# A change to a kernel

A Trainium2 kernel in raw Bass. Each change is traced through the code before it is run; then its result is given, and at the end why.

## The inputs

The reference program's inputs, by name, type and shape:

~~~text
L0_attn_x: float32 [1, 2048, 128]
L0_attn_W1: float32 [128, 512]
L0_attn_b1: float32 [512]
L0_attn_W2: float32 [128, 128]
L0_attn_b2: float32 [128]
L0_attn_gamma: float32 [128]
L0_attn_beta: float32 [128]
L0_ffn_w_gate: float32 [352, 128]
L0_ffn_w_up: float32 [352, 128]
L0_ffn_w_down: float32 [128, 352]
~~~

## The kernel

This version passes the check below.

~~~python
from contextlib import ExitStack
import concourse.bass as bass
from concourse import mybir
F32 = mybir.dt.float32
BF16 = mybir.dt.bfloat16
U32 = mybir.dt.uint32
ALU = mybir.AluOpType
ACT = mybir.ActivationFunctionType
AX_X = mybir.AxisListType.X
P = 128
EPS = 1e-5
BLOCK = 16
FP4_MAX = 6.0
SCALE_MIN = 1e-12
JUST_BELOW = 1.0 - 2.0 ** -22
UP = 2.0 ** 8
EXPONENT = 0x7F800000
MAGIC = (22 << 23) | 0x400000
MAGIC_MIN = 1.5 * 2.0 ** 22 * UP
Q_TERMS = (0, 0, 1, 1, 0, 2)
K_TERMS = (0, 1, 0, 1, 2, 0)
WIDTHS = (256,) * 6 + (128,) * 4
class Count:
    def __init__(self):
        self.n = 0
    def next(self):
        self.n += 1
        return self.n
def build(nc, x, W1, b1, W2, b2, gamma, beta, w_gate, w_up, w_down, out):
    _, S, D = x.shape
    FF = w_gate.shape[0]
    HD = 8
    CH = 512
    NCH = S // CH
    KT = S // P
    TPC = CH // P
    SLOTS = 8
    M = 4
    FEAT = 3
    PARTS = 5
    TERMS = len(Q_TERMS)
    RING = 3
    SB = 3
    LAG = 2
    WARM_UP = 6
    KEEP_WARM = {"xqT": 22, "gate": 2, "hqT": 17, "down": 1}
    FT = [(0, P), (P, P), (2 * P, FF - 2 * P)]
    NBF = FF // BLOCK
    NBD = D // BLOCK
    assert D == P and len(FT) == 3 and sum(WIDTHS) == S
    x_v = x[0].rearrange("(t p) d -> p t d", p=P)
    out_v = out[0].rearrange("(t p) d -> p t d", p=P)
    Q0 = [sum(WIDTHS[:c]) for c in range(len(WIDTHS))]
    STEPS = [(c, g, i) for c, w in enumerate(WIDTHS) for g in range(M * w // CH) for i in range(KT)]
    BEGIN = [STEPS.index((c, 0, 0)) for c in range(len(WIDTHS))] + [len(STEPS)]
    M_ORDER = (0, 2, 1, 3)
    def ms(c, g):
        per = CH // WIDTHS[c]
        return M_ORDER[g * per:(g + 1) * per]
    def group(c, g, a):
        some = ms(c, g)
        return [(m, b) for m in some[a * len(some) // 2:(a + 1) * len(some) // 2] for b in range(2)]
    AV = [6 + c % 2 for c in range(len(WIDTHS))]
    def spare_bank(at):
        return 13 - AV[STEPS[at - LAG][0]] if at >= LAG else 7
    PREP_AT = {2: ("k", 1280), 5: ("v", 2), 7: ("k", 1792), 9: ("v", 3), 11: ("u", 0), 13: ("q", 256),
               15: ("u", 1), 17: ("q", 512), 19: ("u", 2), 21: ("q", 1024), 23: ("u", 3), 25: ("q", 1536),
               27: ("w2", 0), 29: ("gate", 0), 31: ("up", 0), 33: ("down", 0)}
    TAIL = KT - 1
    WIDE, DENSE = KT - 6, KT - 2
    EVEN = {"y": 3, "xqT": 7, "gate": 9, "up": 11, "hqT": 15, "down": 17}
    ODD = {"y": 18, "xqT": 22, "gate": 24, "up": 26, "hqT": 30, "down": 31}
    TILE_AT = {t: (BEGIN[t // 2 + 1], ODD if t % 2 else EVEN) for t in range(WIDE)}
    for t in range(WIDE, DENSE):
        TILE_AT[t] = (BEGIN[WIDE // 2 + 1] + LAG + 12 * (t - WIDE),
                      {"y": 0, "xqT": 4, "gate": 5, "up": 7, "hqT": 10, "down": 11})
    TILE_AT[DENSE] = (BEGIN[-2] + LAG, {"y": 1, "xqT": 5, "gate": 6, "up": 8, "hqT": 12})
    JOB_AT = {at: (kind, i, None) for at, (kind, i) in PREP_AT.items()}
    for t, (base, offsets) in TILE_AT.items():
        JOB_AT |= {base + d: (kind, 0, t) for kind, d in offsets.items()}
    JOBS = [JOB_AT[at] for at in sorted(JOB_AT)]
    JOB_BANK = [spare_bank(at) for at in sorted(JOB_AT)]
    job_no = {job: k for k, job in enumerate(JOBS)}
    ACT_JOBS = [k for k, (kind, i, tile) in enumerate(JOBS)
                if kind in ("k", "q", "v", "u") or (kind == "gate" and tile is not None)]
    VEC_JOBS = [k for k in range(len(JOBS)) if k not in ACT_JOBS]
    def chunk_of(tile):
        return max(c for c in range(len(WIDTHS)) if Q0[c] <= tile * P)
    UNITS = [("k", 0, 256), ("q", 0, 256), ("k", 256, 512), ("k", 768, 512), ("k", 1280, 512), ("k", 1792, 256),
             ("q", 256, 256), ("q", 512, 512), ("q", 1024, 512), ("q", 1536, 512)]
    unit_no = {unit[:2]: n for n, unit in enumerate(UNITS)}
    with ExitStack() as ctx:
        def sb(name, shape, dt=F32):
            return ctx.enter_context(nc.sbuf_tensor(name, shape, dt))
        def sem(name):
            return ctx.enter_context(nc.semaphore(name))
        ps = ctx.enter_context(nc.psum_tensor("ps", [P, 8, CH], F32))
        ident = sb("ident", [P, P])
        mean_mat = sb("mean_mat", [P, P])
        ones_row = sb("ones_row", [1, P])
        minus_half = sb("minus_half", [P, 1])
        eps_col = sb("eps_col", [P, 1])
        zeros = sb("zeros", [P, CH], BF16)
        table_probe = sb("table_probe", [P, 1])
        x_sb = sb("x_sb", [P, KT, D])
        w1_sb = sb("w1_sb", [D, 4 * D])
        w1_qk = sb("w1_qk", [D, 2, D])
        b1_col = sb("b1_col", [P, 3])
        BV = 3 * 32
        b1v_rows = sb("b1v_rows", [BV, D])
        b1v_resid = sb("b1v_resid", [BV, D])
        b1v_parts = sb("b1v_parts", [BV, 3, D], BF16)
        ones_bf16 = sb("ones_bf16", [BV, P], BF16)
        w2_sb = sb("w2_sb", [D, D])
        b2_row = sb("b2_row", [1, D])
        gamma_col = sb("gamma_col", [P, 1])
        beta_col = sb("beta_col", [P, 1])
        beta_mat = sb("beta_mat", [P, P])
        w2_gamma = sb("w2_gamma", [D, D])
        w2_centred = sb("w2_centred", [D, D])
        y_bias = sb("y_bias", [P, D])
        wgate_n = sb("wgate_n", [P, 3, D])
        wup_n = sb("wup_n", [P, 3, D])
        wdown_n = sb("wdown_n", [P, FF])
        wgate_t = sb("wgate_t", [D, FF])
        wup_t = sb("wup_t", [D, FF])
        wdown_t = sb("wdown_t", [P, 3, D])
        xT = sb("xT", [D, S])
        feat = sb("feat", [P, FEAT, CH])
        parts = sb("parts", [P, PARTS, 3, CH], BF16)
        uT = sb("uT", [P, S])
        v_sb = sb("v_sb", [P, 2, TPC * D])
        v_pad = sb("v_pad", [P, KT, M, D])
        k_stack = sb("k_stack", [P, SLOTS, S], BF16)
        q_stack = sb("q_stack", [P, SLOTS, S], BF16)
        attn = sb("attn", [P, RING, 2, 2, CH])
        zu = sb("zu", [P, CH])
        class Rows:
            def __init__(self, buffers):
                (self.stats, self.mv, self.ve, self.rstd, self.amax, self.scale, self.rscale, self.x1p,
                 self.x1, self.xn, self.magic, self.gate, self.hqT, self.x2) = buffers
        shapes = {"stats": [P, 6], "mv": [P, 3, 2], "ve": [P, 1], "rstd": [P, 3], "amax": [P, NBF],
                  "scale": [P, NBF], "rscale": [P, NBF], "x1p": [P, D], "x1": [P, D],
                  "xn": [P, FF], "magic": [P, FF], "gate": [P, FF], "hqT": [P, 3, P], "x2": [P, D]}
        ROWS = [Rows([sb(f"{name}_{k}", shape) for name, shape in shapes.items()]) for k in "ab"]
        TAIL_ROWS = ROWS[TAIL % 2]
        xqT = sb("xqT", [D, 2, P])
        TAIL_Z, TAIL_Y, TAIL_XQT, TAIL_GATE, TAIL_UP, TAIL_DOWN = 6, 5, 6, 0, 1, 6
        TAIL_HQT, BEFORE_TAIL_DOWN = (4, 0, 5), 4
        x_loaded = [sem(f"x_loaded{n}") for n in range(5)]
        zeros_ready, ident_ready, consts_ready = sem("zeros_ready"), sem("ident_ready"), sem("consts_ready")
        b1_rows_loaded, b1_permuted, b1_made = sem("b1_rows_loaded"), sem("b1_permuted"), sem("b1_made")
        b1_ready = sem("b1_ready")
        b1v_loaded, b1v_ready = sem("b1v_loaded"), sem("b1v_ready")
        w1_kq_loaded, w1_uv_loaded, w1_k_ready = sem("w1_kq_loaded"), sem("w1_uv_loaded"), sem("w1_k_ready")
        w1_q_ready, w_loaded = sem("w1_q_ready"), sem("w_loaded")
        head_mm, head_act = sem("head_mm"), sem("head_act")
        split_done = sem("split_done")
        stack_zeroed, v_zeroed_early, v_zeroed, v_padded = (sem("stack_zeroed"), sem("v_zeroed_early"), sem("v_zeroed"),
                                                            sem("v_padded"))
        stacked = [sem(f"stacked{n}") for n in range(len(UNITS))]
        stacked_by_pool = [sem(f"stacked_by_pool{n}") for n in range(3)]
        scores_ready, attn_ready = sem("scores_ready"), sem("attn_ready")
        av_done, av_taken = sem("av_done"), sem("av_taken")
        job_made, job_by_act, job_by_vec = sem("job_made"), sem("job_by_act"), sem("job_by_vec")
        w2_ready, wq_ready = sem("w2_ready"), sem("wq_ready")
        vec_order, pool_order = sem("vec_order"), sem("pool_order")
        var_ready, rstd_ready = sem("var_ready"), sem("rstd_ready")
        xq_ready, hq_ready = sem("xq_ready"), sem("hq_ready")
        before_tail_down, tail_z, tail_y = sem("before_tail_down"), sem("tail_z"), sem("tail_y")
        tail_xqT, tail_xqT_copied = sem("tail_xqT"), sem("tail_xqT_copied")
        tail_gate, tail_silu, tail_up = sem("tail_gate"), sem("tail_silu"), sem("tail_up")
        tail_hqT, tail_hqT_by_act, tail_hqT_by_vec = sem("tail_hqT"), sem("tail_hqT_by_act"), sem("tail_hqT_by_vec")
        tail_x1, tail_down = sem("tail_x1"), sem("tail_down")
        x2_ready, out_written = sem("x2_ready"), [sem(f"out_written{k}") for k in "ab"]
        HEAD = [("xT", 0, 256, 0), ("k", 0, 256, 1), ("q", 0, 256, 2), ("xT", 256, 512, 3), ("xT", 768, 512, 4),
                ("k", 256, 512, 5), ("xT", 1280, 512, 7), ("xT", 1792, 256, 0), ("v", 0, 512, 6),
                ("k", 768, 512, 7), ("v", 512, 512, 6)]
        B1U_BANK = 2
        head_last = {job[3]: n for n, job in enumerate(HEAD)}
        head_no = {job[:2]: n for n, job in enumerate(HEAD)}
        X_LOADS = [(job[1], job[2]) for job in HEAD if job[0] == "xT"]
        xT_all = max(n for n, job in enumerate(HEAD) if job[0] == "xT") + 1
        W_LOADS = 9
        block = ctx.enter_context(nc.Block())
        b1_rows, b1_rows_by_feature = ROWS[1].gate[0:4, 0:D], ROWS[1].magic[0:4, 0:D]
        def zero_rows(eng, n):
            kind, start, w = UNITS[n]
            to = k_stack if kind == "k" else q_stack
            for t in range(TERMS, HD):
                eng.dma_start(to[t::8, :, start:start + w], zeros[:, 0:w]).then_inc(stacked[n], 16)
        def stack(eng, n, chosen=range(TERMS), by_pool=False):
            done = stacked_by_pool[n] if by_pool else stacked[n]
            kind, start, w = UNITS[n]
            to, terms = (k_stack, K_TERMS) if kind == "k" else (q_stack, Q_TERMS)
            for part in range(3):
                eng.wait_ge(split_done, 3 * n + part + 1)
                for t in (t for t in chosen if terms[t] == part):
                    eng.dma_start(to[t::8, :, start:start + w], parts[:, n % PARTS, part, 0:w]).then_inc(done, 16)
        SHARES = [((0, 1, 4), (2, 5, 3)), ((0, 2, 5), (1, 4, 3)), ((0, 1, 4), (2, 5, 3))]
        BY_DMA = [len(SHARES[0][0]), len(SHARES[1][0]), len(SHARES[2][0]) + HD - TERMS]
        def wait_stack(eng, n):
            if n < len(SHARES):
                eng.wait_ge(stacked[n], 16 * BY_DMA[n])
                eng.wait_ge(stacked_by_pool[n], 16 * len(SHARES[n][1]))
            else:
                eng.wait_ge(stacked[n], 16 * HD)
        def w1_by_feature(i):
            src = w1_sb[:, (2 + i) * D:(3 + i) * D].rearrange("k (h s d) -> k h d s", h=2, d=HD)
            return w1_qk[:, i, :].rearrange("k (h d s) -> k h d s", h=2, d=HD), src
        def load_x(sp, n):
            tiles = slice(X_LOADS[n][0] // P, (X_LOADS[n][0] + X_LOADS[n][1]) // P)
            sp.dma_start(x_sb[:, tiles, :], x_v[:, tiles, :]).then_inc(x_loaded[n], 16)
        @block.sync
        def _(sp):
            load_x(sp, 0)
            sp.dma_start(b1_rows, b1.rearrange("(a n) -> a n", a=4)).then_inc(b1_rows_loaded, 16)
            load_x(sp, 1)
            load_x(sp, 2)
            sp.wait_ge(zeros_ready, 1)
            for n in range(3, len(X_LOADS)):
                load_x(sp, n)
            zero_rows(sp, unit_no[("k", 256)])
            sp.wait_ge(stack_zeroed, 2)
            for n in range(3):
                stack(sp, n, SHARES[n][0])
            for start in (768, 1280, 1792):
                zero_rows(sp, unit_no[("k", start)])
                stack(sp, unit_no[("k", start)])
            for n in range(unit_no[("q", 256)], len(UNITS)):
                zero_rows(sp, n)
                stack(sp, n)
            for n in range(KT):
                sp.wait_ge(x2_ready, n + 1)
                sp.dma_start(out_v[:, n, :], ROWS[n % 2].x2[:, :]).then_inc(out_written[n % 2], 16)
            for k in range(2):
                sp.wait_ge(out_written[k], 16 * (KT // 2))
        @block.gpsimd
        def _(pool):
            order = Count()
            def link(ins):
                ins.then_inc(pool_order, 1)
                pool.wait_ge(pool_order, order.next())
            link(pool.memset(ident[:, :], 0.0))
            pool.affine_select(out=ident[:, :], in_=ident[:, :], compare_op=ALU.not_equal, fill=1.0,
                               base=0, pattern=[[-1, P]], channel_multiplier=1).then_inc(ident_ready, 1)
            pool.memset(v_pad[:, 0:TPC, :, :], 0.0).then_inc(v_zeroed_early, 1)
            pool.memset(ones_row[:, :], 1.0)
            pool.memset(mean_mat[:, :], 1.0 / D)
            pool.memset(minus_half[:, :], -0.5)
            pool.memset(eps_col[:, :], EPS)
            pool.memset(beta_mat[:, :], 1.0).then_inc(consts_ready, 1)
            pool.wait_ge(b1v_loaded, 3 * 16)
            link(pool.tensor_copy(b1v_parts[:, 0, :], b1v_rows[:, :]))
            link(pool.tensor_tensor(b1v_resid[:, :], b1v_rows[:, :], b1v_parts[:, 0, :], ALU.subtract))
            link(pool.tensor_copy(b1v_parts[:, 1, :], b1v_resid[:, :]))
            link(pool.tensor_tensor(b1v_parts[:, 2, :], b1v_resid[:, :], b1v_parts[:, 1, :], ALU.subtract))
            link(pool.tensor_copy(b1v_parts[32:33, 0, :], b1v_parts[32:33, 1, :]))
            pool.tensor_copy(b1v_parts[64:65, 0, :], b1v_parts[64:65, 2, :]).then_inc(b1v_ready, 1)
            pool.wait_ge(stack_zeroed, 2)
            for n in range(3):
                stack(pool, n, SHARES[n][1], by_pool=True)
            def pad_v(c):
                if c:
                    pool.wait_ge(v_zeroed, c)
                else:
                    pool.wait_ge(v_zeroed_early, 1)
                if ("v", c * CH) in head_no:
                    pool.wait_ge(head_act, head_no[("v", c * CH)] + 1)
                else:
                    pool.wait_ge(job_by_act, ACT_JOBS.index(job_no[("v", c, None)]) + 1)
                for m in range(M):
                    src = v_sb[:, c % 2, :].rearrange("p (t j n) -> p t j n", t=TPC, j=4)
                    to = v_pad[:, c * TPC:(c + 1) * TPC, m, :].rearrange("p t (j n) -> p t j n", j=4)
                    cols = slice(m * HD, (m + 1) * HD)
                    last = pool.tensor_copy(to[:, :, :, cols], src[:, :, :, cols])
                last.then_inc(v_padded, 1)
            pad_v(0)
            loads = [(w2_sb[:, :], W2), (gamma_col[:, :], gamma.rearrange("(p a) -> p a", a=1)),
                     (beta_col[:, :], beta.rearrange("(p a) -> p a", a=1)),
                     (b2_row[:, :], b2.rearrange("(a n) -> a n", a=1))]
            for to, w in ((wgate_n, w_gate), (wup_n, w_up)):
                loads += [(to[:, 0:2, :], w[0:2 * P, :].rearrange("(t p) d -> p t d", p=P)),
                          (to[0:FT[2][1], 2, :], w[2 * P:FF, :])]
            loads.append((wdown_n[:, :], w_down))
            assert len(loads) == W_LOADS
            with nc.allow_non_contiguous_dma(reason="gamma and beta onto partitions"):
                for to, frm in loads:
                    pool.dma_start(to, frm).then_inc(w_loaded, 16)
            pad_v(1)
            pad_v(2)
            pad_v(3)
            var_no = Count()
            def rstd(r, which):
                pool.wait_ge(var_ready, var_no.next())
                link(pool.tensor_tensor(r.ve[:, :], r.mv[:, which, 1:2], eps_col[:, :], ALU.add))
                pool.tensor_tensor(r.rstd[:, which:which + 1], r.ve[:, :], minus_half[:, :],
                                   ALU.pow).then_inc(rstd_ready, 1)
            for tile in range(TAIL - 1):
                for which in range(3):
                    rstd(ROWS[tile % 2], which)
            before = ROWS[(TAIL - 1) % 2]
            rstd(before, 0)
            rstd(before, 1)
            rstd(TAIL_ROWS, 0)
            rstd(before, 2)
            rstd(TAIL_ROWS, 1)
            rstd(TAIL_ROWS, 2)
        @block.tensor
        def _(pe):
            def mm(to, lhsT, rhs, start=True, stop=True):
                return pe.matmul(to, lhsT, rhs, start=start, stop=stop, skip_group_check=True)
            def columns(n, strips):
                step = 32 if strips else n
                return [slice(a, min(a + step, n)) for a in range(0, n, step)]
            def mm_rows(bank, a, lhsT, rhs, n, m=P, strips=True, **kw):
                for rows in columns(m, strips):
                    last = mm(ps[rows, bank, a:a + n], lhsT[:, rows], rhs, **kw)
                return last
            def turn(bank, a, src, n, m=P):
                return pe.transpose(ps[0:m, bank, a:a + n], src[:, 0:m], ident[0:n, 0:n])
            def turn_in_strips(bank, a, src):
                return mm_rows(bank, a, src, ident[:, :], P)
            def project(bank, kind, start, w, strips=True):
                weights = {"u": w1_sb[:, 0:D], "q": w1_qk[:, 0, :], "k": w1_qk[:, 1, :]}[kind]
                return mm_rows(bank, 0, weights, xT[:, start:start + w], w, strips=strips)
            def project_v(bank, c, strips=True):
                for i in range(TPC):
                    t = (c * TPC + i) * P
                    mm_rows(bank, i * P, xT[:, t:t + P], w1_sb[:, D:2 * D], P, strips=strips, start=(i == 0), stop=False)
                return mm_rows(bank, 0, ones_bf16, b1v_parts[:, 0:1, :].broadcast_to([BV, TPC, D]), CH, strips=strips,
                               start=False)
            pe.wait_ge(zeros_ready, 1)
            for _ in range(WARM_UP):
                mm(ps[:, 7, :], zeros[:, 0:P], zeros[:, :])
            pe.wait_ge(ident_ready, 1)
            before = {}
            for n, (kind, start, w, bank) in enumerate(HEAD):
                if bank in before:
                    pe.wait_ge(head_act, before[bank] + 1)
                before[bank] = n
                if kind == "xT":
                    pe.wait_ge(x_loaded[X_LOADS.index((start, w))], 16)
                    for i in range(w // P):
                        last = pe.transpose(ps[:, bank, i * P:(i + 1) * P], x_sb[:, start // P + i, :], ident[:, :])
                else:
                    pe.wait_ge(head_act, max(k for k, job in enumerate(HEAD)
                                             if job[0] == "xT" and job[1] < start + w) + 1)
                    if kind == "v":
                        pe.wait_ge(b1_ready, 1)
                        pe.wait_ge(b1v_ready, 1)
                        pe.wait_ge(w1_uv_loaded, 16)
                        last = project_v(bank, start // CH, strips=False)
                    else:
                        pe.wait_ge(w1_k_ready if kind == "k" else w1_q_ready, 1)
                        last = project(bank, kind, start, w, strips=False)
                last.then_inc(head_mm, 1)
                if n == 0:
                    pe.wait_ge(b1_permuted, 1)
                    mm(ps[:, 6, 1:3], b1_rows_by_feature, ident[0:4, 2:4]).then_inc(b1_made, 1)
                elif (kind, start) == ("k", 256):
                    mm(ps[:, B1U_BANK, 0:1], b1_rows, ident[0:4, 0:1]).then_inc(b1_made, 1)
            pe.wait_ge(head_act, xT_all)
            pe.wait_ge(b1_ready, 2)
            def wait_stacked(c, g, i):
                if c == g == 0 and ("k", i * P) in unit_no:
                    wait_stack(pe, unit_no[("k", i * P)])
                if g == i == 0 and ("q", Q0[c]) in unit_no:
                    wait_stack(pe, unit_no[("q", Q0[c])])
            def scores(at):
                c, g, i = STEPS[at]
                w = WIDTHS[c]
                wait_stacked(c, g, i)
                for a in range(2):
                    n = 2 * at + a
                    bank = 2 * (n % SB)
                    if n >= SB:
                        pe.wait_ge(attn_ready, n - SB + 1)
                    else:
                        pe.wait_ge(head_act, max(head_last[bank], head_last[bank + 1]) + 1)
                    for k, (m, b) in enumerate(group(c, g, a)):
                        for half in range(2):
                            rows = slice(64 * half, 64 * half + 64)
                            last = mm(ps[:, bank + half, k * w:(k + 1) * w],
                                      k_stack[rows, M * b + m, i * P:(i + 1) * P],
                                      q_stack[rows, M * b + m, Q0[c]:Q0[c] + w])
                    last.then_inc(scores_ready, 1)
            def times_v(at):
                c, g, i = STEPS[at]
                w = WIDTHS[c]
                if c == g == 0 and i % TPC == 0:
                    pe.wait_ge(v_padded, i // TPC + 1)
                if g == i == 0:
                    wait_spare(AV[c], at + LAG)
                for a in range(2):
                    pe.wait_ge(attn_ready, 2 * at + a + 1)
                    for k, (m, b) in enumerate(group(c, g, a)):
                        for half in range(2):
                            cols = slice(32 * (2 * half + b), 32 * (2 * half + b) + 32)
                            last = mm(ps[cols, AV[c], 0:w], v_pad[:, i, m, cols],
                                      attn[:, at % RING, a, half, k * w:(k + 1) * w],
                                      start=(m == M_ORDER[0] and i == 0), stop=(m == M_ORDER[-1] and i == KT - 1))
                last.then_inc(av_done, 1)
            def wait_job(k):
                if k in ACT_JOBS:
                    pe.wait_ge(job_by_act, ACT_JOBS.index(k) + 1)
                else:
                    pe.wait_ge(job_by_vec, VEC_JOBS.index(k) + 1)
            def wait_spare(bank, at):
                ks = [k for k, (a, b) in enumerate(zip(sorted(JOB_AT), JOB_BANK)) if b == bank and a < at]
                if ks:
                    wait_job(ks[-1])
                else:
                    pe.wait_ge(head_act, head_last[bank] + 1)
            def job(at):
                kind, i, tile = JOB_AT[at]
                k = job_no[(kind, i, tile)]
                bank = JOB_BANK[k]
                if k:
                    wait_job(k - 1)
                else:
                    pe.wait_ge(head_act, head_last[bank] + 1)
                if at >= BEGIN[1] + LAG:
                    pe.wait_ge(av_taken, STEPS[at - LAG][0])
                if tile is not None:
                    last = behind(kind, tile, bank)
                elif kind == "u":
                    last = project(bank, kind, i * CH, CH)
                elif kind in ("q", "k"):
                    last = project(bank, *UNITS[unit_no[(kind, i)]])
                elif kind == "v":
                    last = project_v(bank, i)
                elif kind == "w2":
                    pe.wait_ge(consts_ready, 1)
                    pe.wait_ge(w2_ready, 1)
                    mm_rows(bank, 0, mean_mat, w2_gamma[:, :], D)
                    mm_rows(bank, D, beta_mat, w2_sb[:, :], D, stop=False)
                    last = mm_rows(bank, D, ones_row, b2_row[:, :], D, start=False)
                elif kind == "down":
                    pe.wait_ge(wq_ready, 3)
                    for t, (f0, fn) in enumerate(FT):
                        last = turn(bank, t * P, wdown_n[:, f0:f0 + fn], P, fn)
                else:
                    pe.wait_ge(wq_ready, 1 if kind == "gate" else 2)
                    src = wgate_n if kind == "gate" else wup_n
                    for t, (f0, fn) in enumerate(FT):
                        last = turn(bank, f0, src[0:fn, t, :], fn)
                last.then_inc(job_made, 1)
            def y_of(tile, small, off):
                c = chunk_of(tile)
                z = zu[:, tile * P - Q0[c]:(tile + 1) * P - Q0[c]]
                turn_in_strips(small, off, z)
                return mm_rows(small, off + P, z, w2_centred[:, :], P)
            def hqT_of(r, bank):
                for t, (f0, fn) in enumerate(FT):
                    last = turn(bank, t * P, r.xn[:, f0:f0 + fn], P, fn)
                return last
            def down_of(r, small, off):
                for t, (f0, fn) in enumerate(FT):
                    last = mm_rows(small, off, r.hqT[0:fn, t, :], wdown_t[0:fn, t, :], D, start=(t == 0), stop=(t == 2))
                return last
            def behind(kind, tile, bank):
                r = ROWS[tile % 2]
                if kind == "y":
                    return y_of(tile, bank, 0)
                if kind == "xqT":
                    pe.wait_ge(xq_ready, tile + 1)
                    return turn_in_strips(bank, 0, r.xn[:, 0:D])
                if kind == "gate":
                    return mm_rows(bank, 0, xqT[:, tile % 2, :], wgate_t[:, :], FF)
                if kind == "up":
                    return mm_rows(bank, 0, xqT[:, tile % 2, :], wup_t[:, :], FF)
                if kind == "hqT":
                    pe.wait_ge(hq_ready, tile + 1)
                    return hqT_of(r, bank)
                return down_of(r, bank, 0)
            for at in range(len(STEPS)):
                scores(at)
                if at >= LAG:
                    times_v(at - LAG)
                if at in JOB_AT:
                    job(at)
            for at in range(len(STEPS) - LAG, len(STEPS)):
                times_v(at)
            def keep_warm(piece):
                for _ in range(KEEP_WARM.get(piece, 0)):
                    mm(ps[:, 2, :], zeros[:, 0:P], zeros[:, :])
            r = TAIL_ROWS
            wait_job(job_no[("hqT", 0, TAIL - 1)])
            down_of(ROWS[(TAIL - 1) % 2], BEFORE_TAIL_DOWN, 0).then_inc(before_tail_down, 1)
            pe.wait_ge(av_taken, len(WIDTHS))
            z = zu[:, TAIL * P - Q0[-1]:KT * P - Q0[-1]]
            turn_in_strips(TAIL_Z, 0, z).then_inc(tail_z, 1)
            mm_rows(TAIL_Y, 0, z, w2_centred[:, :], P).then_inc(tail_y, 1)
            keep_warm("xqT")
            pe.wait_ge(xq_ready, KT)
            pe.transpose(ps[:, TAIL_XQT, 0:P], r.xn[:, 0:D], ident[:, :]).then_inc(tail_xqT, 1)
            keep_warm("gate")
            pe.wait_ge(tail_xqT_copied, 1)
            mm_rows(TAIL_GATE, 0, xqT[:, TAIL % 2, :], wgate_t[:, :], FF).then_inc(tail_gate, 1)
            mm_rows(TAIL_UP, 0, xqT[:, TAIL % 2, :], wup_t[:, :], FF).then_inc(tail_up, 1)
            pe.wait_ge(tail_x1, 1)
            mm_rows(TAIL_DOWN, 0, ident, r.x1[:, :], D, stop=False)
            keep_warm("hqT")
            pe.wait_ge(hq_ready, KT)
            for t, (f0, fn) in enumerate(FT):
                turn(TAIL_HQT[t], 0, r.xn[:, f0:f0 + fn], P, fn).then_inc(tail_hqT, 1)
            keep_warm("down")
            for t, (f0, fn) in enumerate(FT):
                if t == 1:
                    pe.wait_ge(tail_hqT_by_vec, 1)
                else:
                    pe.wait_ge(tail_hqT_by_act, t // 2 + 1)
                last = mm_rows(TAIL_DOWN, 0, r.hqT[0:fn, t, :], wdown_t[0:fn, t, :], D, start=False, stop=(t == 2))
            last.then_inc(tail_down, 1)
        @block.scalar
        def _(act):
            def silu(to, frm, **kw):
                return act.activation(to, frm, ACT.Silu, **kw)
            act.dma_start(w1_sb[:, 2 * D:4 * D], W1[:, 2 * D:4 * D]).then_inc(w1_kq_loaded, 16)
            act.wait_ge(zeros_ready, 2)
            for part in range(3):
                act.dma_start(b1v_rows[32 * part:32 * part + 1, :],
                              b1[D:2 * D].rearrange("(a n) -> a n", a=1)).then_inc(b1v_loaded, 16)
            act.dma_start(w1_sb[:, 0:2 * D], W1[:, 0:2 * D]).then_inc(w1_uv_loaded, 16)
            silu(table_probe[:, :], zeros[:, 0:1])
            def project(kind, c, bank):
                if kind == "v":
                    if c >= 2:
                        act.wait_ge(v_padded, c - 1)
                    return silu(v_sb[:, c % 2, :], ps[:, bank, :])
                if kind == "u":
                    return silu(uT[:, c * CH:(c + 1) * CH], ps[:, bank, :], bias=b1_col[:, 0:1])
                n = unit_no[(kind, c)]
                w = UNITS[n][2]
                if n >= FEAT:
                    act.wait_ge(split_done, 3 * (n - FEAT + 1))
                return silu(feat[:, n % FEAT, 0:w], ps[:, bank, 0:w],
                            bias=b1_col[:, 1:2] if kind == "q" else b1_col[:, 2:3])
            for n, (kind, start, w, bank) in enumerate(HEAD):
                act.wait_ge(head_mm, n + 1)
                if kind == "xT":
                    last = act.activation(xT[:, start:start + w], ps[:, bank, 0:w], ACT.Copy)
                else:
                    if (kind, start) == ("k", 0):
                        act.wait_ge(b1_ready, 1)
                    last = project(kind, start // CH if kind == "v" else start, bank)
                last.then_inc(head_act, 1)
                if n == 0:
                    act.wait_ge(w1_kq_loaded, 16)
                    act.activation(*w1_by_feature(0), ACT.Copy).then_inc(w1_q_ready, 1)
            def job(at):
                kind, i, tile = JOB_AT[at]
                k = job_no[(kind, i, tile)]
                if k not in ACT_JOBS:
                    return
                act.wait_ge(job_made, k + 1)
                if (kind, i) == ("u", 0):
                    act.wait_ge(b1_ready, 2)
                if tile is None:
                    project(kind, i, JOB_BANK[k]).then_inc(job_by_act, 1)
                else:
                    silu(ROWS[tile % 2].gate[:, :], ps[:, JOB_BANK[k], 0:FF]).then_inc(job_by_act, 1)
            for at in range(len(STEPS)):
                for a in range(2):
                    n = 2 * at + a
                    act.wait_ge(scores_ready, n + 1)
                    if a == 0 and at >= RING:
                        act.wait_ge(av_done, at - RING + 1)
                    b = 2 * (n % SB)
                    silu(attn[:, at % RING, a, :, :], ps[:, b:b + 2, :]).then_inc(attn_ready, 1)
                    if a == 0 and at - 1 in JOB_AT:
                        job(at - 1)
            r = TAIL_ROWS
            act.wait_ge(tail_xqT, 1)
            act.activation(xqT[:, TAIL % 2, :], ps[:, TAIL_XQT, 0:P], ACT.Copy).then_inc(tail_xqT_copied, 1)
            act.wait_ge(tail_gate, 1)
            silu(r.gate[:, :], ps[:, TAIL_GATE, 0:FF]).then_inc(tail_silu, 1)
            for t in (0, 2):
                fn = FT[t][1]
                act.wait_ge(tail_hqT, t + 1)
                act.activation(r.hqT[0:fn, t, :], ps[0:fn, TAIL_HQT[t], 0:P], ACT.Copy).then_inc(tail_hqT_by_act, 1)
        @block.vector
        def _(dve):
            order = Count()
            rstd_no, variances = Count(), Count()
            def link(ins):
                ins.then_inc(vec_order, 1)
                dve.wait_ge(vec_order, order.next())
            def wait_made(kind, i, tile):
                k = job_no[(kind, i, tile)]
                dve.wait_ge(job_made, k + 1)
                return JOB_BANK[k]
            def wait_taken(kind, i, tile):
                dve.wait_ge(job_by_vec, VEC_JOBS.index(job_no[(kind, i, tile)]) + 1)
            def split(kind, start):
                n = unit_no[(kind, start)]
                w = UNITS[n][2]
                if (kind, start) in head_no:
                    dve.wait_ge(head_act, head_no[(kind, start)] + 1)
                else:
                    dve.wait_ge(job_by_act, ACT_JOBS.index(job_no[(kind, start, None)]) + 1)
                if n >= PARTS:
                    wait_stack(dve, n - PARTS)
                f, p = feat[:, n % FEAT, 0:w], parts[:, n % PARTS, :, 0:w]
                dve.tensor_copy(p[:, 0, :], f).then_inc(split_done, 1)
                dve.wait_ge(split_done, 3 * n + 1)
                link(dve.tensor_tensor(f, f, p[:, 0, :], ALU.subtract))
                dve.tensor_copy(p[:, 1, :], f).then_inc(split_done, 1)
                dve.wait_ge(split_done, 3 * n + 2)
                dve.tensor_tensor(p[:, 2, :], f, p[:, 1, :], ALU.subtract).then_inc(split_done, 1)
            class Blocks:
                def __init__(self, src, dst, nparts, nb, r):
                    def wide(t):
                        return t.unsqueeze(2).broadcast_to([nparts, nb, BLOCK])
                    self.src, self.dst = src, dst
                    self.amax, self.scale = r.amax[0:nparts, 0:nb], r.scale[0:nparts, 0:nb]
                    self.rscale = r.rscale[0:nparts, 0:nb]
                    self.wide_scale, self.wide_rscale = wide(self.scale), wide(self.rscale)
                    self.xn, self.magic = r.xn[0:nparts, 0:nb * BLOCK], r.magic[0:nparts, 0:nb * BLOCK]
                    self.xn_blocks = self.xn.rearrange("p (b k) -> p b k", k=BLOCK)
            def biggest(t):
                return dve.tensor_reduce(t.amax, t.src, AX_X, ALU.max, apply_absolute_value=True)
            def to_grid(t, factor, done):
                link(dve.reciprocal(t.rscale, t.scale))
                link(dve.scalar_tensor_tensor(out=t.xn_blocks, in0=t.src, scalar=factor, in1=t.wide_rscale,
                                              op0=ALU.mult, op1=ALU.mult))
                link(dve.tensor_scalar(t.magic.bitcast(U32), t.xn.bitcast(U32), EXPONENT, MAGIC,
                                       ALU.bitwise_and, ALU.bitwise_or))
                link(dve.scalar_tensor_tensor(out=t.xn, in0=t.magic, scalar=MAGIC_MIN, in1=t.xn,
                                              op0=ALU.max, op1=ALU.add))
                link(dve.scalar_tensor_tensor(out=t.xn, in0=t.magic, scalar=MAGIC_MIN, in1=t.xn,
                                              op0=ALU.max, op1=ALU.subtract))
                last = dve.scalar_tensor_tensor(out=t.dst, in0=t.xn_blocks, scalar=-1.0 / UP, in1=t.wide_scale,
                                                op0=ALU.mult, op1=ALU.mult)
                return last if done is None else last.then_inc(done, 1)
            def fp4(t, done=None):
                link(biggest(t))
                link(dve.tensor_scalar(t.scale, t.amax, 1.0 / FP4_MAX, SCALE_MIN, ALU.mult, ALU.max))
                return to_grid(t, JUST_BELOW * UP, done)
            def take_av(c):
                w = WIDTHS[c]
                dve.wait_ge(av_done, BEGIN[c + 1])
                for tile in range(TAIL):
                    if chunk_of(tile) == c - 1:
                        dve.wait_ge(job_made, job_no[("y", 0, tile)] + 1)
                dve.scalar_tensor_tensor(out=zu[:, 0:w], in0=ps[:, AV[c], 0:w], scalar=1.0 / S,
                                         in1=uT[:, Q0[c]:Q0[c] + w], op0=ALU.mult, op1=ALU.mult).then_inc(av_taken, 1)
            def statistics(src, which, r):
                dve.bn_stats(r.stats[:, :], src)
                dve.drain()
                dve.bn_aggr(r.mv[:, which, :], r.stats[:, :]).then_inc(var_ready, 1)
                variances.next()
            def wait_mean():
                dve.wait_ge(var_ready, variances.n)
            def normalise(src, to, which, r):
                return dve.tensor_scalar(to, src, r.mv[:, which, 0:1], r.rstd[:, which:which + 1],
                                         ALU.subtract, ALU.mult)
            def y_plus_x(r, y, tile):
                dve.wait_ge(rstd_ready, rstd_no.next())
                return dve.scalar_tensor_tensor(out=r.x1p[:, :], in0=y, scalar=r.rstd[:, 0:1],
                                                in1=x_sb[:, tile, :], op0=ALU.mult, op1=ALU.add)
            def quantised_x(r, x1_ready=None):
                centred = r.gate[:, 0:D]
                t = Blocks(centred.rearrange("p (b k) -> p b k", k=BLOCK),
                           r.xn[:, 0:D].rearrange("p (b k) -> p b k", k=BLOCK), P, NBD, r)
                wait_mean()
                link(dve.tensor_scalar(centred, r.x1p[:, :], r.mv[:, 1, 0:1], JUST_BELOW * UP, ALU.subtract, ALU.mult))
                link(biggest(t))
                link(dve.tensor_scalar(t.amax, t.amax, 1.0 / (FP4_MAX * JUST_BELOW * UP), None, ALU.mult))
                dve.wait_ge(rstd_ready, rstd_no.next())
                link(dve.tensor_scalar(t.scale, t.amax, r.rstd[:, 1:2], SCALE_MIN, ALU.mult, ALU.max))
                to_grid(t, r.rstd[:, 1:2], xq_ready)
                x1 = normalise(r.x1p[:, :], r.x1[:, :], 1, r)
                if x1_ready is None:
                    link(x1)
                else:
                    x1.then_inc(x1_ready, 1)
            def quantised_h(r):
                fp4(Blocks(r.gate[:, :].rearrange("p (b k) -> p b k", k=BLOCK),
                           r.xn[:, :].rearrange("p (b k) -> p b k", k=BLOCK), P, NBF, r), hq_ready)
            def finish(tile):
                r = ROWS[tile % 2]
                if tile >= 2:
                    dve.wait_ge(out_written[tile % 2], 16 * (tile // 2))
                normalise(r.x1p[:, :], r.x2[:, :], 2, r).then_inc(x2_ready, 1)
            def to_quantised_x(tile):
                r = ROWS[tile % 2]
                bank = wait_made("y", 0, tile)
                statistics(ps[:, bank, 0:P], 0, r)
                y_plus_x(r, ps[:, bank, P:2 * P], tile).then_inc(job_by_vec, 1)
                wait_taken("y", 0, tile)
                statistics(r.x1p[:, :], 1, r)
                quantised_x(r)
            def copy_xqT(tile):
                bank = wait_made("xqT", 0, tile)
                dve.tensor_copy(xqT[:, tile % 2, :], ps[:, bank, 0:P]).then_inc(job_by_vec, 1)
            def to_quantised_h(tile):
                r = ROWS[tile % 2]
                bank = wait_made("up", 0, tile)
                dve.wait_ge(job_by_act, ACT_JOBS.index(job_no[("gate", 0, tile)]) + 1)
                dve.tensor_tensor(r.gate[:, :], r.gate[:, :], ps[:, bank, 0:FF], ALU.mult).then_inc(job_by_vec, 1)
                wait_taken("up", 0, tile)
                quantised_h(r)
            def copy_hqT(tile):
                r = ROWS[tile % 2]
                fn = FT[2][1]
                bank = wait_made("hqT", 0, tile)
                dve.tensor_copy(r.hqT[:, 0:2, :].rearrange("p t n -> p (t n)"), ps[:, bank, 0:2 * P])
                dve.tensor_copy(r.hqT[0:fn, 2, :], ps[0:fn, bank, 2 * P:3 * P]).then_inc(job_by_vec, 1)
            def to_out(tile):
                r = ROWS[tile % 2]
                bank = wait_made("down", 0, tile)
                dve.tensor_tensor(r.x1p[:, :], ps[:, bank, 0:D], r.x1[:, :], ALU.add).then_inc(job_by_vec, 1)
                wait_taken("down", 0, tile)
                statistics(r.x1p[:, :], 2, r)
                dve.wait_ge(rstd_ready, rstd_no.next())
                finish(tile)
            dve.memset(zeros[:, :], 0.0).then_inc(zeros_ready, 1)
            dve.memset(b1v_rows[:, :], 0.0).then_inc(zeros_ready, 1)
            dve.memset(k_stack[:, :, 0:256], 0.0).then_inc(stack_zeroed, 1)
            dve.memset(q_stack[:, :, 0:256], 0.0).then_inc(stack_zeroed, 1)
            dve.memset(ones_bf16[:, :], 1.0)
            dve.wait_ge(b1_rows_loaded, 16)
            dve.tensor_copy(b1_rows_by_feature.rearrange("a (h d s) -> a h d s", h=2, d=HD),
                            b1_rows.rearrange("a (h s d) -> a h d s", h=2, d=HD)).then_inc(b1_permuted, 1)
            dve.wait_ge(w1_kq_loaded, 16)
            dve.tensor_copy(*w1_by_feature(1)).then_inc(w1_k_ready, 1)
            dve.wait_ge(b1_made, 1)
            dve.tensor_copy(b1_col[:, 1:3], ps[:, 6, 1:3]).then_inc(b1_ready, 1)
            def zero_v(c):
                dve.memset(v_pad[:, c * TPC:(c + 1) * TPC, :, :], 0.0).then_inc(v_zeroed, 1)
            split("k", 0)
            split("q", 0)
            dve.wait_ge(b1_made, 2)
            dve.tensor_copy(b1_col[:, 0:1], ps[:, B1U_BANK, 0:1]).then_inc(b1_ready, 1)
            split("k", 256)
            split("k", 768)
            zero_v(1)
            split("k", 1280)
            zero_v(2)
            def quantise_rows(w):
                blocks = w[:, 0:2, :].rearrange("p t (b k) -> p (t b) k", k=BLOCK)
                link(fp4(Blocks(blocks, blocks, P, 2 * NBD, ROWS[0])))
                fn = FT[2][1]
                blocks = w[0:fn, 2, :].rearrange("p (b k) -> p b k", k=BLOCK)
                fp4(Blocks(blocks, blocks, fn, NBD, ROWS[0]), wq_ready)
            split("k", 1792)
            zero_v(3)
            dve.wait_ge(w_loaded, 16 * W_LOADS)
            quantise_rows(wgate_n)
            split("q", 256)
            quantise_rows(wup_n)
            split("q", 512)
            dve.wait_ge(consts_ready, 1)
            dve.tensor_scalar(w2_gamma[:, :], w2_sb[:, :], gamma_col[:, 0:1], None, ALU.mult)
            dve.tensor_scalar(beta_mat[:, :], beta_mat[:, :], beta_col[:, 0:1], None, ALU.mult).then_inc(w2_ready, 1)
            blocks = wdown_n[:, :].rearrange("p (b k) -> p b k", k=BLOCK)
            fp4(Blocks(blocks, blocks, P, NBF, ROWS[0]), wq_ready)
            split("q", 1024)
            split("q", 1536)
            bank = wait_made("w2", 0, None)
            dve.tensor_tensor(w2_centred[:, :], w2_gamma[:, :], ps[:, bank, 0:D], ALU.subtract)
            dve.tensor_copy(y_bias[:, :], ps[:, bank, D:2 * D]).then_inc(job_by_vec, 1)
            wait_taken("w2", 0, None)
            dve.tensor_tensor(x_sb[:, :, :], x_sb[:, :, :], y_bias[:, :].unsqueeze(1).broadcast_to([P, KT, D]),
                              ALU.add)
            bank = wait_made("gate", 0, None)
            dve.tensor_copy(wgate_t[:, :], ps[:, bank, 0:FF]).then_inc(job_by_vec, 1)
            bank = wait_made("up", 0, None)
            dve.tensor_copy(wup_t[:, :], ps[:, bank, 0:FF]).then_inc(job_by_vec, 1)
            bank = wait_made("down", 0, None)
            dve.tensor_copy(wdown_t[:, 0:2, :].rearrange("p t n -> p (t n)"), ps[:, bank, 0:2 * P])
            fn = FT[2][1]
            dve.tensor_copy(wdown_t[0:fn, 2, :], ps[0:fn, bank, 2 * P:3 * P]).then_inc(job_by_vec, 1)
            for at in range(BEGIN[1], len(STEPS)):
                if at - LAG in BEGIN:
                    take_av(BEGIN.index(at - LAG) - 1)
                kind, _, tile = JOB_AT.get(at, (None, None, None))
                if tile is None:
                    continue
                if kind == "y":
                    to_quantised_x(tile)
                elif kind == "xqT":
                    copy_xqT(tile)
                elif kind == "up":
                    to_quantised_h(tile)
                elif kind == "hqT":
                    copy_hqT(tile)
                elif kind == "down":
                    to_out(tile)
            take_av(len(WIDTHS) - 1)
            r, before = TAIL_ROWS, ROWS[(TAIL - 1) % 2]
            dve.wait_ge(tail_z, 1)
            statistics(ps[:, TAIL_Z, 0:P], 0, r)
            dve.wait_ge(before_tail_down, 1)
            link(dve.tensor_tensor(before.x1p[:, :], ps[:, BEFORE_TAIL_DOWN, 0:D], before.x1[:, :], ALU.add))
            statistics(before.x1p[:, :], 2, before)
            dve.wait_ge(tail_y, 1)
            link(y_plus_x(r, ps[:, TAIL_Y, 0:P], TAIL))
            statistics(r.x1p[:, :], 1, r)
            rstd_before = rstd_no.next()
            quantised_x(r, tail_x1)
            dve.wait_ge(rstd_ready, rstd_before)
            finish(TAIL - 1)
            dve.wait_ge(tail_silu, 1)
            dve.wait_ge(tail_up, 1)
            link(dve.tensor_tensor(r.gate[:, :], r.gate[:, :], ps[:, TAIL_UP, 0:FF], ALU.mult))
            quantised_h(r)
            dve.wait_ge(tail_hqT, 2)
            dve.tensor_copy(r.hqT[:, 1, :], ps[:, TAIL_HQT[1], 0:P]).then_inc(tail_hqT_by_vec, 1)
            dve.wait_ge(tail_down, 1)
            statistics(ps[:, TAIL_DOWN, 0:D], 2, r)
            wait_mean()
            link(dve.tensor_scalar(r.x1p[:, :], ps[:, TAIL_DOWN, 0:D], r.mv[:, 2, 0:1], None, ALU.subtract))
            dve.wait_ge(out_written[TAIL % 2], 16 * (TAIL // 2))
            dve.wait_ge(rstd_ready, rstd_no.next())
            dve.tensor_scalar(r.x2[:, :], r.x1p[:, :], r.rstd[:, 2:3], None, ALU.mult).then_inc(x2_ready, 1)
_INS = ["L0_attn_x", "L0_attn_W1", "L0_attn_b1", "L0_attn_W2", "L0_attn_b2", "L0_attn_gamma", "L0_attn_beta",
        "L0_ffn_w_gate", "L0_ffn_w_up", "L0_ffn_w_down"]
def kernel(**inputs):
    import numpy as np
    import concourse.bacc as bacc
    from concourse.bass_utils import run_bass_kernel_spmd
    nc = bacc.Bacc("TRN2", target_bir_lowering=False, num_devices=1)
    arrays, args = {}, []
    for name in _INS:
        a = np.ascontiguousarray(inputs[name])
        arrays[f"in_{name}"] = a
        args.append(nc.dram_tensor(f"in_{name}", a.shape, mybir.dt.from_np(a.dtype), kind="ExternalInput").ap())
    shape = inputs["L0_attn_x"].shape
    out = nc.dram_tensor("out", shape, F32, kind="ExternalOutput").ap()
    build(nc, *args, out)
    r = run_bass_kernel_spmd(nc, [arrays], core_ids=[0])
    return r.results[0]["out"]
~~~

## The check

Each version is built for the chip and then run in the instruction-level simulator with its race detector on. The run must end, and the outputs must be finite and agree with the reference within bounds. A version can fail by a data race, a semaphore race, a deadlock, NaN or inf, wrong values, a read of memory that it has not written, or a refusal by the build. The simulator fills memory that was never written with NaN and refuses most reads of bytes that still belong to an earlier tile.

## Change 1, to the kernel above

~~~diff
--- before.py
+++ after.py
@@ -17,6 +17,11 @@
 EXPONENT = 0x7F800000
 MAGIC = (22 << 23) | 0x400000
 MAGIC_MIN = 1.5 * 2.0 ** 22 * UP
+LOG2_E = 1.4426950408889634
+ROUND = 1.5 * 2.0 ** 23 + 127
+Y_MAX, Y_MIN = 120.0, -125.0
+POWERS = (1.00000007, -0.69314697, 0.2402212, -0.05550713, 0.00967554, -0.00132765)
+LAST = POWERS[5]
 Q_TERMS = (0, 0, 1, 1, 0, 2)
 K_TERMS = (0, 1, 0, 1, 2, 0)
 WIDTHS = (256,) * 6 + (128,) * 4
@@ -71,6 +76,11 @@
     EVEN = {"y": 3, "xqT": 7, "gate": 9, "up": 11, "hqT": 15, "down": 17}
     ODD = {"y": 18, "xqT": 22, "gate": 24, "up": 26, "hqT": 30, "down": 31}
     TILE_AT = {t: (BEGIN[t // 2 + 1], ODD if t % 2 else EVEN) for t in range(WIDE)}
+    BY_VEC = range(WIDE - 1)
+    SLOW_EVEN = {"y": 3, "xqT": 7, "gate": 8, "up": 10, "hqT": 16, "down": 18}
+    SLOW_ODD = {"y": 19, "xqT": 23, "gate": 24, "up": 26, "hqT": 32, "down": 34}
+    for t in BY_VEC:
+        TILE_AT[t] = (BEGIN[t // 2 + 1], SLOW_ODD if t % 2 else SLOW_EVEN)
     for t in range(WIDE, DENSE):
         TILE_AT[t] = (BEGIN[WIDE // 2 + 1] + LAG + 12 * (t - WIDE),
                       {"y": 0, "xqT": 4, "gate": 5, "up": 7, "hqT": 10, "down": 11})
@@ -82,7 +92,7 @@
     JOB_BANK = [spare_bank(at) for at in sorted(JOB_AT)]
     job_no = {job: k for k, job in enumerate(JOBS)}
     ACT_JOBS = [k for k, (kind, i, tile) in enumerate(JOBS)
-                if kind in ("k", "q", "v", "u") or (kind == "gate" and tile is not None)]
+                if kind in ("k", "q", "v", "u") or (kind == "gate" and tile is not None and tile not in BY_VEC)]
     VEC_JOBS = [k for k in range(len(JOBS)) if k not in ACT_JOBS]
     def chunk_of(tile):
         return max(c for c in range(len(WIDTHS)) if Q0[c] <= tile * P)
@@ -695,6 +705,34 @@
             def copy_xqT(tile):
                 bank = wait_made("xqT", 0, tile)
                 dve.tensor_copy(xqT[:, tile % 2, :], ps[:, bank, 0:P]).then_inc(job_by_vec, 1)
+            def activate_gate(tile):
+                r = ROWS[tile % 2]
+                y, n, f = r.gate[:, :], r.magic[:, :], r.xn[:, :]
+                spare = r.hqT[:, :, :].rearrange("p t n -> p (t n)")[:, 0:FF]
+                bank = wait_made("gate", 0, tile)
+                dve.tensor_scalar(y, ps[:, bank, 0:FF], -LOG2_E, Y_MAX, ALU.mult, ALU.min).then_inc(job_by_vec, 1)
+                wait_taken("gate", 0, tile)
+                link(dve.tensor_scalar(n, y, Y_MIN, None, ALU.max))
+                link(dve.tensor_scalar(spare, n, ROUND, None, ALU.add))
+                link(dve.scalar_tensor_tensor(out=f, in0=spare, scalar=ROUND, in1=n,
+                                              op0=ALU.subtract, op1=ALU.subtract))
+                link(dve.tensor_scalar(n.bitcast(U32), spare.bitcast(U32), 23, None, ALU.logical_shift_left))
+                link(dve.scalar_tensor_tensor(out=spare, in0=f, scalar=POWERS[4] / LAST, in1=f, op0=ALU.add, op1=ALU.mult))
+                for power in (3, 2, 1):
+                    link(dve.scalar_tensor_tensor(out=spare, in0=spare, scalar=POWERS[power] / LAST, in1=f,
+                                                  op0=ALU.add, op1=ALU.mult))
+                link(dve.scalar_tensor_tensor(out=spare, in0=spare, scalar=POWERS[0] / LAST, in1=n,
+                                              op0=ALU.add, op1=ALU.mult))
+                link(dve.tensor_scalar(spare, spare, LAST, 1.0, ALU.mult, ALU.add))
+                link(dve.reciprocal(f, spare))
+            def gated_h(tile):
+                r = ROWS[tile % 2]
+                bank = wait_made("up", 0, tile)
+                dve.scalar_tensor_tensor(out=r.gate[:, :], in0=r.gate[:, :], scalar=-1.0 / LOG2_E, in1=ps[:, bank, 0:FF],
+                                         op0=ALU.mult, op1=ALU.mult).then_inc(job_by_vec, 1)
+                wait_taken("up", 0, tile)
+                link(dve.tensor_tensor(r.gate[:, :], r.gate[:, :], r.xn[:, :], ALU.mult))
+                quantised_h(r)
             def to_quantised_h(tile):
                 r = ROWS[tile % 2]
                 bank = wait_made("up", 0, tile)
@@ -783,6 +821,10 @@
                     to_quantised_x(tile)
                 elif kind == "xqT":
                     copy_xqT(tile)
+                elif kind == "gate" and tile in BY_VEC:
+                    activate_gate(tile)
+                elif kind == "up" and tile in BY_VEC:
+                    gated_h(tile)
                 elif kind == "up":
                     to_quantised_h(tile)
                 elif kind == "hqT":
~~~

### Trace

1. The diff, hunk by hunk.
 - Constants `LOG2_E`, `ROUND`, `Y_MAX`, `Y_MIN`, `POWERS` and `LAST` are added.
 - `BY_VEC = range(WIDE - 1)` with `SLOW_EVEN` and `SLOW_ODD` replaces the job offsets of those tiles in `TILE_AT`, hence `JOB_AT`, `JOBS` and `JOB_BANK`.
 - `ACT_JOBS` loses the gate jobs of those tiles, and `VEC_JOBS` gains them. `job_by_act` and `job_by_vec` counts move.
 - `activate_gate` and `gated_h` are new Vector code. They touch `r.gate`, `r.magic`, `r.xn`, `r.hqT`, the job's PSUM bank and `job_by_vec`.
 - The Vector loop dispatches "gate" and "up" to them.

2. Constants of the schedule. The widths sum to 2048, so S = 2048, KT = 16, TAIL = 15, WIDE = 10 and DENSE = 14. A 256-wide chunk has 2 groups of 16 steps, and a 128-wide chunk has one. `BEGIN` is 0, 32, 64, 96, 128, 160, 192, 208, 224, 240, 256. `BY_VEC` is tiles 0 to 8. Tile 9 keeps `ODD`.

3. Do the slow offsets collide with other jobs? For tiles 0 and 1 the base is 32: even jobs stand at 35, 39, 40, 42, 48, 50, and odd jobs at 51, 55, 56, 58, 64, 66. `PREP_AT` ends at 33, so nothing meets there. Tile 2 has base 64 and starts with y at 67, after 66. Tiles 6 and 7 have base 128; tile 7 ends with hqT at 160 and down at 162, and tile 8 starts at 163.

4. The last pair is mixed. Tile 8 has base `BEGIN[5]` = 160 with `SLOW_EVEN`: 163, 167, 168, 170, 176, and down at 160 + 18 = 178. Tile 9 has base 160 with `ODD`: y at 160 + 18 = 178, then 182, 184, 186, 190, 191. Both claim 178. `JOB_AT |= {base + d: (kind, 0, t) ...}` runs over `TILE_AT` in key order, so tile 9's entry overwrites tile 8's. `JOB_AT[178]` is ("y", 0, 9), and ("down", 0, 8) is in neither `JOB_AT` nor `JOBS`.

5. Does a lookup of the missing job stop the build? For a tile's down job, `wait_taken("down", ...)` and `wait_made("down", ...)` run only in `to_out(tile)`, which is called only for an entry of `JOB_AT`. The Tensor tail asks for `job_no[("hqT", 0, TAIL - 1)]`, and `take_av` asks for y jobs; all exist. No assertion checks distinct keys. The build does not stop here.

6. Consequence for output. `to_out(8)` is never emitted, so `finish(8)` and its `x2_ready` increment are missing. `x2_ready` gets increments from tiles 0 to 7, 9 to 13, 14 and 15: 15 in total. The Sync queue runs `for n in range(KT): sp.wait_ge(x2_ready, n + 1)`, and its last trip needs 16. Nothing else increments that semaphore, so the wait never ends.

7. Consequence for GpSimd. `for tile in range(TAIL - 1): for which in range(3)` plus six tail calls needs 48 `var_ready` values. The Vector engine makes three per tile except tile 8, which has two: 47. GpSimd's 48th `wait_ge(var_ready, ...)` never ends either.

8. Does an earlier hang or a race come first? After tile 8, GpSimd is one entry late: tile 9's first variance triggers `rstd(ROWS[0], 2)`. Its `rstd_ready` still lets `y_plus_x(9)` pass, since `rstd_no` also skipped one; it reads tile 7's old finite rstd. GpSimd writes `ROWS[1].rstd[:, 0:1]` only after the next `var_ready`, whose `bn_aggr` follows `wait_taken("y", ...)`. For `finish(9)`, the late write of column 2 follows tile 10's first `bn_aggr`, behind `dve.drain()`. These shifted accesses are still ordered by the printed lines.

9. Does the output reuse race? DMA n = 8 now goes after tile 9's `finish` and reads old `ROWS[0].x2`. `finish(10)` waits `out_written[0]` >= 80, which includes n = 8. DMA n = 9 goes after tile 10, and `finish(11)` waits `out_written[1]` >= 80, including n = 9. The pattern repeats through `finish(14)`, which waits 112, and the last Vector wait on `out_written[1]`, 16 * 7 = 112, met by n = 13, issued after tile 14. No race, and the Vector engine itself ends.

10. Jobs crossing a chunk edge. Tile 1's hqT at 64 takes bank 13 - AV[1] = 6; down at 66 takes bank 13 - AV[2] = 7. `times_v(64)` writes bank 6 after `wait_spare(6, 66)`, which waits for the hqT copy. The job at 66 waits `av_taken` >= 2; the Vector order is copy at 64, `take_av(1)` at 66, then `to_out(1)`. `take_av(1)` needs `av_done` 64, given by `times_v(63)` at 65. No cycle.

11. Engine counters. `VEC_JOBS` follows `JOBS` order, and the Vector loop handles gate before up in that order, so `wait_taken("gate", ...)` equals its own count. The Scalar side returns on `k not in ACT_JOBS`. `gated_h` needs no `job_by_act`, since `activate_gate` wrote `r.gate` under waits.

12. Buffers of `activate_gate`. `r.xn` was last read by the xqT transpose, and `copy_xqT` waited for its `job_made`. `r.hqT` was last read by the down matmul of tile t - 2, waited in `to_out`. `spare` is 0:FF of 384 columns, FF being at most 384. Every in-place op stands behind `link`. `gated_h` has one PSUM input, within the limit the Trainium skill gives for Vector.

13. Arithmetic. `ROUND` adds 127 to the low mantissa bits; the shift by 23 gives exponents from 2 to 247. `f` is rounded minus n, so the alternating `POWERS` match 2 to the -f. The result is 1/(1 + exp(-x)), and multiplying by y * (-1/LOG2_E) restores x. The Trainium skill says logical shifts are exact on the 32-bit lane. Nothing here is at fault.

14. Weighing. The collision at step 178 is certain on every schedule. It also yields wrong values for tile 8 and shifted rstd values, but the run cannot reach a comparison: Sync waits for `x2_ready` 16 with 15 available, and GpSimd for `var_ready` 48 with 47. A race from the shifted rstd order is possible only if the drain is not credited. The forecast is a hang.

Verdict before the run: it deadlocks (chance of passing: 2 in 100).

### Result

The version failed with a data race.

~~~text
RaceCondition: Single-core race (core 0)
WRITE(rstd_b) without proper synchronization with prior op READ(rstd_b) which is DVE instruction #706, but this WRITE is only synchronized with DVE instructions through #705.
Prior Instruction I-10443 : DVE TensorScalarPtr wait:S[rstd_ready]>=44 out=[dt.float32@x1p_b_set:[[128, 128], [1, 128]]] in=[dt.float32@ps_set+2560:[[4096, 128], [1, 128]], dt.float32@rstd_b_set:[[3, 128], [1, 1]], dt.float32@x_sb_set+1920:[[2048, 128], [1, 128]]] op0=AluOpType.mult reverse0=False op1=AluOpType.add reverse1=False apply_transpose=False is_tensor_scalar_addr=False is_scalar_tensor_tensor=True is_tensor_tensor_scan=False negate_second_output=False  update:S[vec_order]++1
Current Instruction I-447 :  PL TensorTensor wait:S[pool_order]>=51 out=[dt.float32@rstd_b_set:[[3, 128], [1, 1]]] in=[dt.float32@ve_b_set:[[1, 128], [1, 1]], dt.float32@minus_half_set:[[1, 128], [1, 1]]] op=AluOpType.pow  update:S[rstd_ready]++1
~~~

## Trying a fix

Step 4's key collision at 178 is the fault. Tile 8's missing variance leaves `y_plus_x(15)` (DVE #706) waiting `rstd_ready` 44; its own value is GpSimd's 45th (`pool_order` 51), the racing write to `rstd_b`. Tile 8's down needs its own step, before 178, where tile 9 starts.

~~~diff
--- before.py
+++ after.py
@@ -78,5 +78,5 @@
     TILE_AT = {t: (BEGIN[t // 2 + 1], ODD if t % 2 else EVEN) for t in range(WIDE)}
     BY_VEC = range(WIDE - 1)
-    SLOW_EVEN = {"y": 3, "xqT": 7, "gate": 8, "up": 10, "hqT": 16, "down": 18}
+    SLOW_EVEN = {"y": 3, "xqT": 7, "gate": 8, "up": 10, "hqT": 16, "down": 17}
     SLOW_ODD = {"y": 19, "xqT": 23, "gate": 24, "up": 26, "hqT": 32, "down": 34}
     for t in BY_VEC:
~~~

Tile 8's down moves to 177, which no other job holds, so `to_out(8)` is emitted, the variances number 48 and `x2_ready` reaches 16. Each rstd again matches its consumer. Every even down follows its hqT by one step, and `wait_job(k - 1)` orders the copy before it. The remaining risk is a fault of the new gate code, such as values out of bounds, which the race hid. Chance of passing: 90 in 100.

The patched version passed the check.

The run confirms that the slot at 177 removes the race and that no second fault of the gate code fails the check; it was not run on a chip. The patch cures the fault. It gives up one of the two steps between hqT and down for all five even `BY_VEC` tiles, though only tile 8 collided. `BY_VEC = range(WIDE - 2)` would free 178 too, at the price of tile 8's Vector gate; it is untested.

## Why change 1 failed

A dict keeps one entry per key, and `JOB_AT |=` keeps the later one; GpSimd's list of rstd entries is fixed and counts by position. Before the change `EVEN` ended at 17 and `ODD` began at 18, so each wait met its own entry. On a chip, by the code's own terms, tile 8's result would be missing, scales would be stale from tile 9 up to the tail (`y_plus_x` of tile 9 reads the one left by tile 7), and Sync would wait without end (not run).

The trace in hindsight. Step 8 went wrong. It followed the lag through tiles 9 and 10 and concluded "These shifted accesses are still ordered by the printed lines", assuming that every later tile looks alike. The tail differs: `statistics(before.x1p[:, :], 2, before)` stands between tile 15's z statistics and `y_plus_x(r, ps[:, TAIL_Y, 0:P], TAIL)`. Its signal frees GpSimd's next entry just where two tiles interleave, and the read follows with no wait for that entry.

Step 14 is false too in saying that a race is possible "only if the drain is not credited". The drain orders `bn_stats` before `bn_aggr`; it cannot order a read issued after the signal that frees the writer. The collision of step 4, the 15 of 16 `x2_ready` and the 47 of 48 `var_ready` stand, but the race is reported before the hang. The patched version restores these counts, so it has neither fault.

To carry over. When a schedule change drops an entry that signals another engine's fixed work list, carry the off-by-one count through to the interleaved tail, comparing each wait value with the list entry it now stands for, before calling the result a hang.
